# A change to a kernel

A Trainium2 kernel in Tile for eight cores. Each change is traced through the code before it is run; then its result is given, and at the end why.

## The inputs

From the reference program:

~~~python
kernel_name = 'mk_adaln_d1_jaxref_r4_26d60f'
~~~

The reference program's inputs, by name, type and shape, before any split over the cores:

~~~text
L0_attn_X: bfloat16 [2, 1024, 512]
L0_attn_W_in: bfloat16 [512, 1536]
L0_attn_b_in: bfloat16 [1536]
L0_attn_W_out: bfloat16 [512, 512]
L0_attn_b_out: bfloat16 [512]
L0_attn_gamma: bfloat16 [512]
L0_attn_beta: bfloat16 [512]
L0_ffn_gate_w: bfloat16 [512, 8]
L0_ffn_w_gate: bfloat16 [8, 512, 352]
L0_ffn_w_up: bfloat16 [8, 512, 352]
L0_ffn_w_down: bfloat16 [8, 352, 512]
L0_ffn_sw_gate: bfloat16 [512, 704]
L0_ffn_sw_up: bfloat16 [512, 704]
L0_ffn_sw_down: bfloat16 [704, 512]
L0_c: bfloat16 [2, 512]
L0_wmod: bfloat16 [512, 3072]
~~~

## The kernel

This version passes the check below. Parts that the changes do not touch are left out, as marked.

~~~python
import numpy as np
import ml_dtypes
import concourse.bass as bass
from concourse import mybir
from concourse.kernels.custom_comms.operand import DstId, remote_transfer
from concourse.libnrt import PhysicalAddress, get_dma_mask_from_physical, logical_to_physical_core_id
AF = mybir.ActivationFunctionType
ALU = mybir.AluOpType
F32 = mybir.dt.float32
BF = mybir.dt.bfloat16
U32 = mybir.dt.uint32
I32 = mybir.dt.int32
CAP = 64
GROUPS = [list(range(8))]
def input_shard_spec():
    return {
        "L0_attn_X": ("core_a", ("core_b", "hbm"), None),
        "L0_c": ("core_a", None),
    }
def _core_table():
    tab = np.zeros((8, 128, 544), np.float32)
    inv = 1.0 / 10000.0 ** (np.arange(0, 256, 2, dtype=np.float32) / np.float32(256))
    for r in range(8):
        for t in range(2):
            pos = (r % 4) * 256 + t * 128 + np.arange(128, dtype=np.float32)
            ang = (pos[:, None] * inv[None, :]).astype(np.float32)
            tab[r, :, t * 128 : (t + 1) * 128] = np.cos(ang)
            tab[r, :, 256 + t * 128 : 256 + (t + 1) * 128] = np.sin(ang)
        b = r // 4
        tab[r, :, 512 + 16 * b : 512 + 16 * b + 16] = 1.0
    return tab.astype(ml_dtypes.bfloat16)
def _shared_table():
    tab = np.zeros((128, 512), np.float32)
    tab[:, 0:128] = np.eye(128)
    tab[:, 128:256] = np.triu(np.ones((128, 128)), 1)
    tab[:, 256:384] = 1.0
    tab[:, 384:512] = np.arange(128)[None, :]
    return tab.astype(ml_dtypes.bfloat16)
def _pick_table():
    tab = np.zeros((20, 388), np.float32)
    for row in range(20):
        which = (0, 1, 2, 1, 2)[row // 4]
        tab[row, which * 128 : which * 128 + 128] = 1.0
        tab[row, 384 + row % 4] = 1.0
    return tab.astype(ml_dtypes.bfloat16)
def _route(rank_logical, logical, node):
    first = logical - logical % 8
    src = logical_to_physical_core_id(rank_logical, node, trn_type="TRN2")
    dst = logical_to_physical_core_id(first, node, trn_type="TRN2")
    return dst, get_dma_mask_from_physical(src, dst)
def kernel(tc, ins, outs):
    nc = tc.nc
    X, Win, b_in = ins["L0_attn_X"], ins["L0_attn_W_in"], ins["L0_attn_b_in"]
    Wout, b_out = ins["L0_attn_W_out"], ins["L0_attn_b_out"]
    gamma, beta = ins["L0_attn_gamma"], ins["L0_attn_beta"]
# ... lines 56 to 60 left out
    def sync_after(later, earlier):
        tc.add_manual_dep(
            later.ins, earlier.ins.name,
            mybir.DependencyInfo(mybir.DependencyClass.Sync, mybir.DependencyReason.DATA),
            reason="loads behind the exchange",
        )
    with (
        tc.sbuf_pool(name="w", bufs=1) as wp,
        tc.psum_pool(name="ps", bufs=4) as pp,
        tc.psum_pool(name="kv", bufs=4) as kvp,
    ):
        def bank(dt=F32):
            return pp.tile([128, 512 if dt == F32 else 1024], dt, tag="ps", name="ps")
        def kbank():
            return kvp.tile([128, 512], F32, tag="kv", name="kv")
        engs = {mybir.EngineType.PE, mybir.EngineType.Activation, mybir.EngineType.DVE, mybir.EngineType.Pool, mybir.EngineType.SP}
        with tc.sbuf_pool(name="a", bufs=1) as ap, tc.sbuf_pool(name="r", bufs=2) as rp, tc.manual_schedule(engines=engs):
            warm = ap.tile([1, 2], F32, name="warm")
            nc.vector.memset(warm[:], 0.0)
            nc.scalar.activation(warm[:, 1:2], warm[:, 0:1], AF.Silu)
            aall = ap.tile([128, 8, 4], F32, name="aall")
# ... lines 82 to 84 left out
            x = ap.tile([128, 2, 512], BF, name="x", tag="x")
            xv = X[0].rearrange("(t p) d -> p t d", p=128)
            cT = ap.tile([128, 4], BF, name="cT")
            nc.scalar.dma_start(out=cT[:], in_=c_in[0, :].rearrange("(p j) -> p j", j=4))
            for t in range(2):
                nc.sync.dma_start(out=x[:, t, :], in_=xv[:, t, :])
            sht = wp.tile([128, 512], BF, name="sht")
            nc.scalar.dma_start(out=sht[:], in_=sh_tab[:, :])
            gbr = ap.tile([12, 128], BF, name="gbr")
# ... lines 94 to 96 left out
            wms = [ap.tile([128, 4, n], BF, name=f"wm{i}", tag=f"wm{i}") for i, n in enumerate((1024, 512, 1024, 512))]
            wmo = (0, 1024, 1536, 2560)
            def wmcol(i):
                g = (0, 0, 1, 2, 2, 3)[i]
                return wms[g], i * 512 - wmo[g]
            wmv = wmod[:, :].rearrange("(p j) n -> p j n", j=4)
            for j in range(2):
                nc.sync.dma_start(out=wms[0][:, 2 * j : 2 * j + 2, :], in_=wmv[:, 2 * j : 2 * j + 2, 0:1024])
            winq = ap.tile([128, 4, 512], BF, name="winq", tag="winq")
            win = [ap.tile([128, 1024], BF, name=f"win{k}", tag=f"win{k}") for k in range(4)]
            winv = Win[:, :].rearrange("(k p) n -> p k n", p=128)
            nc.sync.dma_start(out=win[0][:], in_=winv[:, 0, 512:1536])
            nc.sync.dma_start(out=wms[1][:], in_=wmv[:, :, 1024:1536])
            for k in range(1, 4):
                nc.sync.dma_start(out=win[k][:], in_=winv[:, k, 512:1536])
            pid = nc.sync.partition_id()
            tab = ap.tile([128, 544], BF, name="tab")
            nc.sync.dma_start(out=tab[:], in_=core_tab[bass.ds(pid, 1), :, :].rearrange("o p n -> p (o n)"))
            nc.sync.dma_start(out=winq[:], in_=winv[:, :, 0:512])
            wout = ap.tile([128, 4, 512], BF, name="wout", tag="wout")
            nc.sync.dma_start(out=wout[:, 0:2, :], in_=Wout[0:256, :].rearrange("(p k) n -> p k n", k=2))
            nc.sync.dma_start(out=wout[:, 2:4, :], in_=Wout[256:512, :].rearrange("(k p) n -> p k n", p=128))
            nc.sync.dma_start(out=wms[2][:], in_=wmv[:, :, 1536:2560])
            late = []
            swg = wp.tile([128, 4, 1408], BF, name="swg")
            nc.sync.dma_start(out=swg[:, :, 0:704], in_=ins["L0_ffn_sw_gate"][:, :].rearrange("(k p) n -> p k n", p=128))
            swd = wp.tile([128, 6, 512], BF, name="swd")
            heat = ap.tile([128, 512], BF, name="heat")
            nc.vector.memset(heat[:], 0.0)
            nhalf = ap.tile([128, 2], F32, name="nhalf")
            nc.vector.memset(nhalf[:], -0.5)
            gbt = ap.tile([128, 4, 33], BF, name="gbt")
            nc.vector.memset(gbt[:], 0.0)
            inv512 = ap.tile([128, 1], BF, name="inv512")
            nc.vector.memset(inv512[:], 1.0 / 512)
            ms = ap.tile([128, 2, 34], BF, name="ms")
            nc.vector.memset(ms[:], 0.0)
            one4 = ap.tile([1, 132], BF, name="one4")
            nc.vector.memset(one4[:], 1.0)
            mrows = ap.tile([128, 256], BF, name="mrows")
            nc.vector.memset(mrows[:], 0.0)
            sbr = ap.tile([128, 1536], BF, name="sbr", tag="sbr")
            nc.gpsimd.memset(sbr[:], 0.0)
            pick = ap.tile([128, 388], BF, name="pick")
            nc.gpsimd.memset(pick[:], 0.0)
            blk = ap.tile([128, 4, 128], BF, name="blk")
            nc.vector.memset(blk[:], 0.0)
            ef = ap.tile([128, 8], F32, name="ef")
            nc.vector.memset(ef[:], float(np.e))
            def heater(n, hot=None):
                hot = hot or bank()
                for _ in range(n):
                    nc.tensor.matmul(hot[:], heat[:, 0:128], heat[:], start=True, stop=True)
            heater(10)
            nc.gpsimd.dma_start(out=sbr[33:34, :], in_=b_in[:].rearrange("(o n) -> o n", o=1))
            nc.gpsimd.dma_start(out=pick[0:20, :], in_=pick_tab[:, :])
            gw = ap.tile([128, 4, 8], BF, name="gw")
            nc.gpsimd.dma_start(out=gw[:], in_=ins["L0_ffn_gate_w"][:, :].rearrange("(k p) e -> p k e", p=128))
            cos = tab[:, 0:256].rearrange("p (t n) -> p t n", t=2)
            sin = tab[:, 256:512].rearrange("p (t n) -> p t n", t=2)
            amask = tab[:, 512:544].rearrange("p (s c) -> p s c", s=8)
            idb = sht[:, 0:128]
            onesb = sht[:, 256:384]
            cs = ap.tile([128, 4], BF, name="cs")
            nc.scalar.activation(cs[:], cT[:], AF.Silu)
            csr = ap.tile([128, 4, 128], BF, name="csr")
            nc.scalar.copy(csr[:], cs[:].rearrange("p (j o) -> p j o", o=1).broadcast_to([128, 4, 128]))
            def bcast(ps, i, js):
                w, o = wmcol(i)
                for j in js:
                    nc.tensor.matmul(ps[:], csr[:, j, :], w[:, j, o : o + 512], start=j == 0, stop=j == 3)
                return ps
            def cols(ps, off, i, js, first, last):
                w, o = wmcol(i)
                for j in js:
                    for q in range(4):
                        nc.tensor.matmul(ps[:, off + q : off + q + 1], w[:, j, o + q * 128 : o + q * 128 + 128], cs[:, j : j + 1], start=first and j == 0 and q == 0, stop=last and j == 3 and q == 3)
            def plus_one(ps, off):
                nc.tensor.matmul(ps[:, off : off + 4], one4[:, 0:128], one4[:, 128:132], start=False, stop=False)
            def rstd(mv, name):
                v = ap.tile([128, 2], F32, name=name + "v")
                r = ap.tile([128, 2], F32, name=name + "r")
                nc.vector.tensor_scalar(v[:], mv[:, :, 1], 1e-5, None, op0=ALU.add)
                nc.gpsimd.tensor_tensor(r[:], v[:], nhalf[:], op=ALU.pow)
                return r
            def stats(src, name):
                mv = ap.tile([128, 2, 2], F32, name=name + "mv")
                st = rp.tile([128, 2, 6], F32, name="st")
                for t in range(2):
                    nc.vector.bn_stats(st[:, t, :], src[:, t, :])
                for t in range(2):
                    nc.vector.bn_aggr(mv[:, t, :], st[:, t, :])
                return mv, rstd(mv, name)
            mv1, r1 = stats(x, "s1")
            pcol = bank()
            cols(pcol, 4, 1, (0, 1), True, False)
            cols(pcol, 0, 0, (0, 1), False, False)
            plus_one(pcol, 4)
            sb = [bank(), None]
            z = ap.tile([128, 2, 512], BF, name="z", tag="t2a")
            for t in range(2):
                nc.vector.tensor_scalar(z[:, t, :], x[:, t, :], mv1[:, t, 0:1], r1[:, t : t + 1], op0=ALU.subtract, op1=ALU.mult)
            nm1 = ap.tile([128, 2], F32, name="nm1")
            sd1 = ap.tile([128, 2], F32, name="sd1")
            nc.vector.scalar_tensor_tensor(sd1[:], mv1[:, :, 1], 1e-5, r1[:], op0=ALU.add, op1=ALU.mult)
            nc.vector.scalar_tensor_tensor(nm1[:], mv1[:, :, 0], -1.0, r1[:], op0=ALU.mult, op1=ALU.mult)
            hb = ap.tile([128, 2, 512], F32, name="hb", tag="t4a")
# ... lines 204 to 206 left out
            for kk in range(2):
                p = bank(BF)
                for t in range(2):
                    for k2 in range(2):
                        k = kk * 2 + k2
                        nc.tensor.transpose(p[:, k2 * 256 + t * 128 : k2 * 256 + t * 128 + 128], z[:, t, k * 128 : k * 128 + 128], idb)
                pz.append(p)
            heater(1, kbank())
            pgb = kvp.tile([128, 1024], BF, tag="kv", name="kv")
            nc.tensor.transpose(pgb[:, 0:12], gbr[:], idb[0:12, 0:12])
            cols(pcol, 4, 1, (2, 3), False, False)
            cols(pcol, 0, 0, (2, 3), False, True)
            heater(3, kbank())
            g32 = ap.tile([128, 12], F32, name="g32")
            nc.vector.tensor_copy(g32[:], pgb[:, 0:12])
            nc.gpsimd.tensor_scalar(gbt[:, :, 0], g32[:, 0:4], -1.0, None, op0=ALU.mult)
            nc.gpsimd.tensor_copy(gbt[:, :, 32], g32[:, 4:8])
            mc = ap.tile([128, 4, 4], F32, name="mc")
            pc2 = pcol[:, 0:8].rearrange("p (a k) -> p a k", a=2)
            nc.vector.tensor_tensor(mc[:, 2:4, :], pc2, g32[:, 0:4].rearrange("p (o k) -> p o k", o=1).broadcast_to([128, 2, 4]), op=ALU.mult)
            nc.vector.tensor_copy(mc[:, 0:2, :], pc2)
            hg = ap.tile([128, 4, 256], BF, name="hg", tag="t2d")
            hT = ap.tile([128, 4, 256], BF, name="hT", tag="t2c")
            def hmake(dst, a, b, k):
                src = pz[k // 2][:, (k % 2) * 256 : (k % 2) * 256 + 256]
                if k < 2:
                    nc.scalar.activation(dst[:, k, :], src, AF.Identity, bias=mc[:, b, k : k + 1], scale=mc[:, a, k : k + 1])
                else:
                    nc.vector.tensor_scalar(dst[:, k, :], src, mc[:, a, k : k + 1], mc[:, b, k : k + 1], op0=ALU.mult, op1=ALU.add)
            for k in range(4):
                hmake(hg, 3, 2, k)
            for k in range(4):
                hmake(hT, 1, 0, k)
            hsq = ap.tile([128, 4, 256], BF, name="hsq", tag="t2b")
            for k in (1, 0):
                nc.vector.tensor_tensor(hsq[:, 2 * k : 2 * k + 2, :], hT[:, 2 * k : 2 * k + 2, :], hT[:, 2 * k : 2 * k + 2, :], op=ALU.mult)
            kv = [[kbank() for _ in range(2)] for _ in range(2)]
            def split(ap2, i):
                return (
                    ap2[:, 512 * i : 512 * i + 256].rearrange("p (n e) -> p e n", e=2),
                    ap2[:, 512 * i + 256 : 512 * i + 512],
                )
            def sbrow(i, k):
                nc.tensor.matmul(sb[i][0:33, :], gbt[:, k, :], win[k][:, i * 512 : i * 512 + 512], start=k == 0, stop=k == 3)
            def kvmm(k, ts=(0, 1)):
                for t in ts:
                    for i in range(2):
                        for h, rhs in enumerate(split(win[k][:], i)):
                            nc.tensor.matmul(kv[t][i][:, h * 256 : h * 256 + 256], hg[:, k, t * 128 : t * 128 + 128], rhs, start=k == 0 and h == 0, stop=False)
            sb[1] = bank()
            sbrow(0, 0)
            sbrow(1, 0)
            kvmm(0)
            g12 = ap.tile([128, 2, 4], F32, name="g12")
            nc.gpsimd.tensor_tensor(g12[:, 1, :], mc[:, 0, :], g32[:, 8:12], op=ALU.add)
            psS = bank()
            for t in range(2):
                for m, src in ((0, hT), (1, hsq)):
                    for k2 in range(4):
                        nc.tensor.matmul(psS[:, 2 * m + t : 2 * m + t + 1], src[:, k2, t * 128 : t * 128 + 128], inv512[:], start=k2 == 0, stop=k2 == 3)
            s4 = ap.tile([128, 2, 2], F32, name="s4")
            nc.vector.tensor_copy(s4[:], psS[:, 0:4].rearrange("p (m t) -> p m t", m=2))
            msq = ap.tile([128, 2], F32, name="msq")
            nc.vector.tensor_tensor(msq[:], s4[:, 0, :], s4[:, 0, :], op=ALU.mult)
            var = ap.tile([128, 2], F32, name="var")
            nc.vector.scalar_tensor_tensor(var[:], s4[:, 1, :], 1e-5, msq[:], op0=ALU.add, op1=ALU.subtract)
            r2 = ap.tile([128, 2], F32, name="r2")
            nc.gpsimd.tensor_tensor(r2[:], var[:], nhalf[:], op=ALU.pow)
            nc.vector.tensor_copy(ms[:, :, 0], s4[:, 0, :])
            pga = bank()
            cols(pga, 0, 2, (0, 1, 2, 3), True, True)
            gcol = ap.tile([128, 4, 4], F32, name="gcol")
            nc.scalar.activation(gcol[:, 0, :], pga[:, 0:4], AF.Copy, scale=2.0)
            nc.scalar.activation(gcol[:, 2, :], pga[:, 0:4], AF.Abs, scale=2.0)
            ghl = ap.tile([128, 5, 4], BF, name="ghl")
            nc.gpsimd.tensor_scalar(gcol[:, 1, :], gcol[:, 0, :], 0.0, -0.5, op0=ALU.is_ge, op1=ALU.add)
            nc.gpsimd.tensor_scalar(gcol[:, 3, :], gcol[:, 2, :], 0.5, None, op0=ALU.max)
            nc.gpsimd.tensor_tensor(gcol[:, 2, :], gcol[:, 3, :], gcol[:, 1, :], op=ALU.mult)
            nc.gpsimd.tensor_copy(ghl[:, 0, :], gcol[:, 2, :])
            nc.gpsimd.tensor_tensor(g12[:, 0, :], mc[:, 1, :], gcol[:, 2, :], op=ALU.mult)
            nc.gpsimd.tensor_tensor(g12[:, 1, :], g12[:, 1, :], gcol[:, 2, :], op=ALU.mult)
            nc.gpsimd.tensor_copy(ghl[:, 1:3, :], g12[:])
            nc.gpsimd.tensor_tensor(ghl[:, 3:5, :], g12[:], ghl[:, 1:3, :], op=ALU.subtract)
            def ones_diag(ps, i):
                nc.tensor.matmul(ps[:], pick[:, i * 128 : i * 128 + 128], blk[:].rearrange("p k n -> p (k n)"), start=True, stop=True)
            nc.vector.tensor_tensor(ms[:, :, 32], var[:], r2[:], op=ALU.mult)
            nc.vector.tensor_tensor(ms[:, :, 33], var[:], r2[:], op=ALU.mult)
            sbrow(0, 1)
            sbrow(1, 1)
            kvmm(1)
            for k in (2, 3):
                sbrow(0, k)
                sbrow(1, k)
            psM = bank()
            for t in range(2):
                nc.tensor.matmul(psM[0:34, t * 128 : t * 128 + 128], ms[:, t, :], idb, start=True, stop=True)
            nc.scalar.copy(mrows[0:34, :], psM[0:34, 0:256])
            nc.scalar.copy(sbr[0:33, 512:1024], sb[0][0:33, :])
            nc.vector.tensor_copy(sbr[0:33, 1024:1536], sb[1][0:33, :])
            pgt = bank(BF)
            nc.tensor.transpose(pgt[0:20, 0:128], ghl[:].rearrange("p i k -> p (i k)"), idb)
            nc.vector.tensor_tensor(
                blk[0:20, :, :],
                pgt[0:20, 0:128].rearrange("p (o n) -> p o n", o=1).broadcast_to([20, 4, 128]),
                pick[0:20, 384:388].rearrange("p (k o) -> p k o", o=1).broadcast_to([20, 4, 128]),
                op=ALU.mult,
            )
            for t in range(2):
                if t == 1:
                    pgh = bank()
                    ones_diag(pgh, 0)
                kvmm(2, (t,))
                kvmm(3, (t,))
                for i in (1, 0):
                    for h, rhs in enumerate(split(sbr[:, :], 1 + i)):
                        nc.tensor.matmul(kv[t][i][:, h * 256 : h * 256 + 256], mrows[:, t * 128 : t * 128 + 128], rhs, start=False, stop=h == 1)
            base = ap.tile([128, 2, 512], F32, name="base", tag="base")
            woutg = ap.tile([128, 4, 512], BF, name="woutg", tag="woutg")
            gah = ap.tile([128, 512], BF, name="gah")
            def woutmake(c, eng):
                eng.tensor_tensor(woutg[:, c, :], wout[:, c, :], gah[:], op=ALU.mult)
            def based(t, step):
                if step == 0:
                    nc.vector.scalar_tensor_tensor(base[:, t, :], pG[0][:], sd1[:, t : t + 1], hb[:, t, :], op0=ALU.add, op1=ALU.mult)
                else:
                    nc.vector.scalar_tensor_tensor(base[:, t, :], pG[1][:], mv1[:, t, 0:1], base[:, t, :], op0=ALU.add, op1=ALU.add)
            sbq = bank()
            for k in range(4):
                nc.tensor.matmul(sbq[0:33, :], gbt[:, k, :], winq[:, k, :], start=k == 0, stop=k == 3)
            qT = ap.tile([128, 2, 256], BF, name="qT", tag="qT")
            qsl = [slice(0, 256, 2), slice(1, 256, 2), slice(256, 384), slice(384, 512)]
            pqs = [bank(), bank()]
            pG = [kbank(), kbank()]
            def qmm(c):
                for k in range(4):
                    nc.tensor.matmul(pqs[c // 2][:, (c % 2) * 256 : (c % 2) * 256 + 256], winq[:, k, qsl[c]], hg[:, k, :], start=k == 0 and c % 2 == 0, stop=False)
            def qfix(c):
                nc.tensor.matmul(pqs[c // 2][:, (c % 2) * 256 : (c % 2) * 256 + 256], sbr[:, qsl[c]], mrows[:], start=False, stop=c % 2 == 1)
            for c in range(2):
                qmm(c)
            psA = bank()
            nrm = ap.tile([128, 2, 2], F32, name="nrm")
            Ps, P1s, ws = [], [], []
            for t in range(2):
                ks = ap.tile([128, 2, 512], BF, name=f"ks{t}")
                nc.scalar.copy(ks[:, 1, :], kv[t][1][:])
                nc.vector.tensor_copy(ks[:, 0, :], kv[t][0][:])
                for i in (1, 0):
                    junk = rp.tile([128, 512], BF, name="junk")
                    nc.scalar.activation(junk[:], ks[:, i, :], AF.Square, scale=2.0 if i == 0 else 1.0, accum_out=nrm[:, t, i : i + 1])
                U = rp.tile([128, 2, 128], BF, name="U")
                W = rp.tile([128, 2, 128], BF, name="W")
                P = ap.tile([128, 512], BF, name=f"P{t}")
                P1 = ap.tile([128, 128], BF, name=f"P1{t}")
                cb2 = cos[:, t : t + 1, :].broadcast_to([128, 2, 128])
                sb2 = sin[:, t : t + 1, :].broadcast_to([128, 2, 128])
                nc.vector.tensor_tensor(U[:], ks[:, :, 0:128], cb2, op=ALU.mult)
                nc.vector.tensor_tensor(W[:], ks[:, :, 128:256], sb2, op=ALU.mult)
# ... lines 365 to 367 left out
                nP1 = ap.tile([128, 128], BF, name=f"nP1{t}")
                nc.vector.scalar_tensor_tensor(nP1[:], U[:, 0, :], -1.0, U[:, 1, :], op0=ALU.mult, op1=ALU.mult)
                w = ap.tile([128, 1], BF, name=f"w{t}")
                pr = rp.tile([128, 1], F32, name="pr")
                nc.gpsimd.tensor_tensor(pr[:], nrm[:, t, 0:1], nrm[:, t, 1:2], op=ALU.mult)
                nc.gpsimd.tensor_tensor(w[:], pr[:], nhalf[:, 0:1], op=ALU.pow)
                if t == 1:
                    nc.scalar.copy(sbr[0:33, 0:512], sbq[0:33, :])
                    nc.scalar.copy(gah[:], pgh[:])
                    woutmake(0, nc.gpsimd)
                acc_terms = [
                    (0, P1[:], w[:, 0:1]), (1, P[:, 0:128], w[:, 0:1]), (1, P[:, 128:256], w[:, 0:1]),
                    (2, P[:, 256:384], w[:, 0:1]), (3, P[:, 384:512], w[:, 0:1]), (1, nP1[:], w[:, 0:1]),
                ]
                for i, (c, l, r) in enumerate(acc_terms):
                    nc.tensor.matmul(psA[:, c : c + 1], l, r, start=t == 0 and i == 0, stop=t == 1 and i == 5)
            amine = ap.tile([128, 4], F32, name="amine")
            acopy = nc.vector.tensor_scalar(amine[:], psA[:, 0:4], 0.125, None, op0=ALU.add)
            cc.remote_dma_broadcast_einops(aall[:], amine[:], remote_sem=recv, repeat="R p f -> S p R f")
            cc.wait_inc(recv, 16, acquire=[aall[:]])
            coll.__exit__(None, None, None)
            woutmake(1, nc.vector)
            woutmake(2, nc.vector)
            woutmake(3, nc.vector)
            qfix(0)
            qfix(1)
            nc.scalar.copy(qT[:], pqs[0][:].rearrange("p (a n) -> p a n", a=2))
            ones_diag(pG[0], 1)
            qmm(2)
            qmm(3)
            qfix(2)
            qfix(3)
            ones_diag(pG[1], 2)
            gsd = ap.tile([128, 512], F32, name="gsd", tag="t2b")
            nc.scalar.activation(gsd[:], pG[0][:], AF.Identity, bias=sd1[:, 1:2])
            nc.gpsimd.tensor_tensor(base[:, 1, :], gsd[:], hb[:, 1, :], op=ALU.mult)
            wgua = wp.tile([128, 8, 4, 704], BF, name="wgua")
            wdna = wp.tile([128, 8, 3, 512], BF, name="wdna")
            swu = ins["L0_ffn_sw_up"][:, :].rearrange("(k p) n -> p k n", p=128)
            late.append(nc.sync.dma_start(out=swg[:, :, 768:1408], in_=swu[:, :, 0:640]))
            sync_after(late[0], acopy)
            nc.sync.dma_start(out=swg[:, :, 704:768], in_=swu[:, :, 640:704])
            nc.sync.dma_start(out=swd[:, 0:5, :], in_=ins["L0_ffn_sw_down"][0:640, :].rearrange("(k p) n -> p k n", p=128))
            nc.sync.dma_start(out=swd[64:128, 5, :], in_=ins["L0_ffn_sw_down"][640:704, :])
            wgu, wdn = [], []
            for e in range(8):
                g, d = wgua[:, e, :, :], wdna[:, e, :, :]
                nc.sync.dma_start(out=g[:, :, 0:352], in_=ins["L0_ffn_w_gate"][e].rearrange("(k p) n -> p k n", p=128))
                nc.sync.dma_start(out=g[:, :, 352:704], in_=ins["L0_ffn_w_up"][e].rearrange("(k p) n -> p k n", p=128))
                wgu.append(g)
                wdn.append(d)
                if e == 3:
                    nc.sync.dma_start(out=wms[3][:], in_=wmv[:, :, 2560:3072])
            for e in range(8):
                nc.sync.dma_start(out=wdn[e][:, 0:2, :], in_=ins["L0_ffn_w_down"][e, 0:256, :].rearrange("(k p) n -> p k n", p=128))
                nc.sync.dma_start(out=wdn[e][32:128, 2, :], in_=ins["L0_ffn_w_down"][e, 256:352, :])
            heater(3)
            am = ap.tile([128, 8, 4], F32, name="am")
            nc.vector.tensor_tensor(am[:], aall[:], amask, op=ALU.mult)
            A = ap.tile([128, 4], F32, name="A")
            nc.vector.tensor_reduce(A[:], am[:].rearrange("p s c -> p c s"), axis=mybir.AxisListType.X, op=ALU.add)
            qa = ap.tile([128, 4, 256], BF, name="qa", tag="qa")
            for c in range(2):
                nc.vector.tensor_scalar(qa[:, c, :], qT[:, c, :], A[:, c : c + 1], None, op0=ALU.mult)
            for c in range(2):
                nc.scalar.activation(qa[:, 2 + c, :], pqs[1][:, c * 256 : c * 256 + 256], AF.Copy, scale=A[:, 2 + c : 3 + c])
            gmn = ap.tile([128, 512], F32, name="gmn", tag="t2d")
            nc.scalar.activation(gmn[:], pG[1][:], AF.Identity, bias=mv1[:, 1, 0:1])
            nc.gpsimd.tensor_tensor(base[:, 1, :], base[:, 1, :], gmn[:], op=ALU.add)
            based(0, 0)
            based(0, 1)
            x2 = wp.tile([128, 2, 512], F32, name="x2")
            pys = []
            for t in range(2):
                py = bank()
                for c in range(4):
                    nc.tensor.matmul(py[:], qa[:, c, t * 128 : t * 128 + 128], woutg[:, c, :], start=c == 0, stop=c == 3)
                pys.append(py)
            pcol2 = bank()
            cols(pcol2, 4, 4, (0, 1, 2, 3), True, False)
            plus_one(pcol2, 4)
            cols(pcol2, 0, 3, (0, 1, 2, 3), False, True)
            mc2 = ap.tile([128, 2, 4], F32, name="mc2")
            heater(5)
            jx = ap.tile([128, 512], BF, name="jx")
            sq = ap.tile([128, 2], F32, name="sq")
            xs = ap.tile([128, 2], F32, name="xs")
            m3 = ap.tile([128, 2], F32, name="m3")
            v3 = ap.tile([128, 2], F32, name="v3")
            r3 = ap.tile([128, 2], F32, name="r3")
            nmr = ap.tile([128, 2], F32, name="nmr")
            for t in range(2):
                nc.vector.scalar_tensor_tensor(x2[:, t, :], pys[t][:], r2[:, t : t + 1], base[:, t, :], op0=ALU.mult, op1=ALU.add, accum_out=xs[:, t : t + 1])
                nc.scalar.activation(jx[:], x2[:, t, :], AF.Square, scale=float(512**-0.5), accum_out=sq[:, t : t + 1])
            nc.scalar.copy(mc2[:], pcol2[:, 0:8].rearrange("p (a k) -> p a k", a=2))
            for t in range(2):
                c = slice(t, t + 1)
                nc.gpsimd.tensor_scalar(m3[:, c], xs[:, c], 1.0 / 512, None, op0=ALU.mult)
                nc.vector.scalar_tensor_tensor(v3[:, c], xs[:, c], -(512.0**-2), xs[:, c], op0=ALU.mult, op1=ALU.mult)
                nc.vector.scalar_tensor_tensor(v3[:, c], sq[:, c], 1e-5, v3[:, c], op0=ALU.add, op1=ALU.add)
                nc.gpsimd.tensor_tensor(r3[:, c], v3[:, c], nhalf[:, c], op=ALU.pow)
            gw32 = ap.tile([128, 4, 8], F32, name="gw32")
            nc.gpsimd.tensor_tensor(gw32[:], gw[:], mc2[:, 1, :].rearrange("p (k o) -> p k o", o=1).broadcast_to([128, 4, 8]), op=ALU.mult)
            gwhl = ap.tile([128, 4, 16], BF, name="gwhl")
            nc.gpsimd.tensor_copy(gwhl[:, :, 0:8], gw32[:])
            nc.gpsimd.tensor_tensor(gwhl[:, :, 8:16], gw32[:], gwhl[:, :, 0:8], op=ALU.subtract)
            sbb = ap.tile([128, 4, 128], BF, name="sbb")
            nc.gpsimd.tensor_copy(sbb[:], mc2[:, 0, :].rearrange("p (k o) -> p k o", o=1).broadcast_to([128, 4, 128]))
            z32 = ap.tile([128, 2, 512], F32, name="z32", tag="t4a")
            zh = ap.tile([128, 2, 512], BF, name="zh", tag="t2a")
            zl = ap.tile([128, 2, 512], BF, name="zl", tag="t2b")
            zhT = ap.tile([128, 4, 256], BF, name="zhT", tag="t2c")
            zlT = ap.tile([128, 4, 256], BF, name="zlT", tag="t2d")
            h2T = wp.tile([128, 4, 256], BF, name="h2T")
            def transp(src):
                ps2 = [bank(BF), bank(BF)]
                for t in range(2):
                    for k in range(4):
                        o = (k % 2) * 256 + t * 128
                        nc.tensor.transpose(ps2[k // 2][:, o : o + 128], src[:, t, k * 128 : k * 128 + 128], idb)
                return ps2
# ... lines 489 to 502 left out
            gts = wp.tile([128, 6, 256], BF, name="gts")
            nc.gpsimd.memset(gts[0:64, 5, :], 0.0)
            nc.gpsimd.memset(swd[0:64, 5, :], 0.0)
            gbv = wp.tile([128, 512], F32, name="gbv")
            def half(ps, w, off):
                for k in (2, 3, 0, 1):
                    nc.tensor.matmul(ps, w[:, k, off : off + 128], h2T[:, k, :], start=k == 2, stop=k == 1)
            sgo = {}
            def shared_mm(j):
                pg = kbank()
                sg = rp.tile([128, 256], BF, name="sgs")
                if j < 5:
                    half(pg[:, 0:256], swg, j * 128)
                    half(pg[:, 256:512], swg, 768 + j * 128)
                    nc.scalar.activation(sg[:], pg[:, 0:256], AF.Silu)
                else:
                    half(pg[:, 0:256], swg, 640)
                    nc.scalar.activation(sg[64:128, :], pg[0:64, 0:256], AF.Silu)
                sgo[j] = sg, pg
            def shared_mul(j):
                sg, pg = sgo[j]
                if j < 5:
                    nc.vector.tensor_tensor(gts[:, j, :], sg[:], pg[:, 256:512], op=ALU.mult)
                else:
                    nc.vector.tensor_tensor(gts[64:128, 5, :], sg[64:128, :], pg[64:128, 0:256], op=ALU.mult)
            def shared(j):
                shared_mm(j)
                shared_mul(j)
# ... lines 531 to 547 left out
            h2 = ap.tile([128, 2, 512], BF, name="h2", tag="qT")
# ... lines 549 to 553 left out
            lg = ap.tile([128, 2, 8], F32, name="lg")
            mx = ap.tile([128, 2, 8], F32, name="mx")
            ix = ap.tile([128, 2, 8], U32, name="ix")
            ixf = ap.tile([128, 2, 2], F32, name="ixf")
            dl = ap.tile([128, 2, 8], F32, name="dl")
            ex = ap.tile([128, 2, 8], F32, name="ex")
            sm = ap.tile([128, 2], F32, name="sm")
            rs = ap.tile([128, 2], F32, name="rs")
            tw = ap.tile([128, 2, 2], F32, name="tw")
            oh = ap.tile([128, 2, 2, 8], BF, name="oh")
            ohw = ap.tile([128, 2, 2, 8], F32, name="ohw")
            sel = ap.tile([128, 2, 8], BF, name="sel")
            posm = ap.tile([128, 2, 8], BF, name="posm")
# ... lines 567 to 592 left out
            G = ap.tile([128, 8, 2, CAP], BF, name="G", tag="qa")
            def places_of(t):
                nc.vector.tensor_tensor(
                    G[:, :, t, :],
                    sht[:, 385 : 385 + CAP].rearrange("p (o c) -> p o c", o=1).broadcast_to([128, 8, CAP]),
                    posm[:, t, :].rearrange("p (e o) -> p e o", o=1).broadcast_to([128, 8, CAP]),
                    op=ALU.is_equal,
                )
# ... lines 601 to 606 left out
            def shdown(h, t, j):
                nc.tensor.matmul(places[h][t][0][:, 0:256], gts[:, j, t * 128 : t * 128 + 128], swd[:, j, h * 256 : h * 256 + 256], start=j == 0, stop=False)
# ... lines 609 to 611 left out
            xg = ap.tile([128, 4, 8, 2, CAP], BF, name="xg", tag="wm2")
# ... lines 613 to 625 left out
            cmax = ap.tile([128, 1], F32, name="cmax")
            over = ap.tile([128, 1], I32, name="over")
            nc.vector.tensor_reduce(cmax[:], ppos[:, 16:32], axis=mybir.AxisListType.X, op=ALU.max)
            nc.vector.tensor_scalar(over[:], cmax[:], float(CAP) + 0.5, None, op0=ALU.is_gt)
            comb = ap.tile([128, 2, 8], BF, name="comb")
# ... lines 631 to 640 left out
            gx = [ap.tile([128, 4, 3, 128], BF, name=f"gx{i}", tag=tg) for i, tg in enumerate(("wout", "woutg"))]
            starts = [0, 128, 224]
            def gateup(e):
                pg, pu = bank(), bank()
                for p, off in ((pg, 0), (pu, 352)):
                    for i, st in enumerate(starts):
                        for k in range(4):
                            nc.tensor.matmul(p[:, i * 128 : i * 128 + 128], wgu[e][:, k, off + st : off + st + 128], xg[:, k, e, :, :], start=i == 0 and k == 0, stop=i == 2 and k == 3)
                sg = rp.tile([128, 384], BF, name="sgx")
                nc.scalar.activation(sg[:], pg[:, 0:384], AF.Silu)
                nc.vector.tensor_tensor(gx[e // 4][:, e % 4, :, :].rearrange("p i c -> p (i c)"), sg[:], pu[:, 0:384], op=ALU.mult)
            gateup(0)
            gateup(1)
            S = [ap.tile([128, 8, 128], BF, name=f"S{t}", tag=f"win{2 + t}") for t in range(2)]
# ... lines 655 to 662 left out
            wsl = ap.tile([128, 8], F32, name="wsl")
# ... lines 664 to 672 left out
            gs = ap.tile([128, 512], F32, name="gs", tag="gs")
            gm = ap.tile([128, 512], F32, name="gm", tag="gm")
# ... lines 675 to 679 left out
            with tc.If(flag > 0, preferred_fallthrough_block=False):
                comb2 = ap.tile([128, 2, 8], F32, name="comb2")
                nc.vector.scalar_tensor_tensor(comb2[:], posm[:], float(CAP) + 0.5, comb[:], op0=ALU.is_gt, op1=ALU.mult)
                with tc.For_i(0, 8) as e:
                    gd2 = ap.tile([128, 3, 256], BF, name="gd2", tag="t2a")
                    for i, st in enumerate(starts):
# ... lines 686 to 690 left out
                        sd = rp.tile([128, 256], BF, name="sd", tag="sgs")
                        nc.scalar.activation(sd[:], pd[:, 0:256], AF.Silu)
                        nc.vector.tensor_tensor(gd2[:, i, :], sd[:], pd[:, 256:512], op=ALU.mult)
                    for t in range(2):
# ... lines 695 to 698 left out
                        yd = ap.tile([128, 512], F32, name="yd", tag="t2b")
# ... lines 700 to 702 left out
            fins = [ap.tile([128, t1 - t0, 256], BF, name=f"fin{n}") for n, (t0, t1, h) in enumerate(pieces)]
            gaths = [ap.tile([128, 8, t1 - t0, 256], BF, name=f"gath{n}", tag=g) for n, ((t0, t1, h), g) in enumerate(zip(pieces, ("wm0", "wm1", "wm3")))]
            ov = out[:, :, :].rearrange("b s d -> (b s) d").rearrange("(r t p) d -> p r t d", r=8, t=2)
            with tc.collective(replica_groups=GROUPS, shared_outs=[g[:] for g in gaths], sems=3) as cc:
                yall = [ap.tile([128, 8, 256], BF, name=f"y{h}", tag=tg) for h, tg in enumerate(("winq", "base"))]
                def down(e, h):
                    py2 = bank()
                    for i in range(3):
                        nc.tensor.matmul(py2[:, 0:256], gx[e // 4][:, e % 4, i, :], wdn[e][:, i, h * 256 : h * 256 + 256], start=i == 0, stop=i == 2)
                    y = yall[h][:, e, :]
                    nc.scalar.activation(y, py2[:, 0:256], AF.Copy, scale=wsl[:, e : e + 1])
                    return y
                def scatter(y, e, h, t):
                    b, o = places[h][t]
                    nc.tensor.matmul(b[:, o : o + 256], S[t][:, e, :], y, start=False, stop=e == 7)
                def finish(h, t):
                    b, o = places[h][t]
                    cs_ = slice(h * 256, h * 256 + 256)
                    tmp = rp.tile([128, 256], F32, name="tmp")
                    nc.vector.tensor_tensor(tmp[:], b[:, o : o + 256], gbv[:, cs_], op=ALU.mult)
                    nc.vector.tensor_tensor(fins[h + h * t][:, t * (1 - h), :], tmp[:], x2[:, t, cs_], op=ALU.add)
# ... lines 724 to 768 left out
~~~

## The check

Each version is built for the chip and then run in the instruction-level simulator with its race detector on. The run must end, and the outputs must be finite and agree with the reference within bounds. A version can fail by a data race, a semaphore race, a deadlock, NaN or inf, wrong values, a read of memory that it has not written, or a refusal by the build. The simulator fills memory that was never written with NaN and refuses most reads of bytes that still belong to an earlier tile. Tile gives a tile its slot at its first write; tiles of one tag take their slots in the order in which the code first writes them, while other ready work may be reordered; a deadlock over slots is found when the kernel is built.

## Change 1, to the kernel above

~~~diff
--- before.py
+++ after.py
@@ -106,9 +106,9 @@
             win = [ap.tile([128, 1024], BF, name=f"win{k}", tag=f"win{k}") for k in range(4)]
             winv = Win[:, :].rearrange("(k p) n -> p k n", p=128)
             nc.sync.dma_start(out=win[0][:], in_=winv[:, 0, 512:1536])
-            nc.sync.dma_start(out=wms[1][:], in_=wmv[:, :, 1024:1536])
             for k in range(1, 4):
                 nc.sync.dma_start(out=win[k][:], in_=winv[:, k, 512:1536])
+            nc.sync.dma_start(out=wms[1][:], in_=wmv[:, :, 1024:1536])
             pid = nc.sync.partition_id()
             tab = ap.tile([128, 544], BF, name="tab")
             nc.sync.dma_start(out=tab[:], in_=core_tab[bass.ds(pid, 1), :, :].rearrange("o p n -> p (o n)"))
@@ -125,18 +125,17 @@
             nc.vector.memset(heat[:], 0.0)
             nhalf = ap.tile([128, 2], F32, name="nhalf")
             nc.vector.memset(nhalf[:], -0.5)
-            gbt = ap.tile([128, 4, 33], BF, name="gbt")
-            nc.vector.memset(gbt[:], 0.0)
+            gbt = ap.tile([128, 4, 2], BF, name="gbt")
             inv512 = ap.tile([128, 1], BF, name="inv512")
             nc.vector.memset(inv512[:], 1.0 / 512)
-            ms = ap.tile([128, 2, 34], BF, name="ms")
+            ms = ap.tile([128, 2, 4, 32], BF, name="ms")
             nc.vector.memset(ms[:], 0.0)
             one4 = ap.tile([1, 132], BF, name="one4")
             nc.vector.memset(one4[:], 1.0)
             mrows = ap.tile([128, 256], BF, name="mrows")
-            nc.vector.memset(mrows[:], 0.0)
-            sbr = ap.tile([128, 1536], BF, name="sbr", tag="sbr")
-            nc.gpsimd.memset(sbr[:], 0.0)
+            sbc = ap.tile([128, 3, 4, 32], BF, name="sbc")
+            nc.gpsimd.memset(sbc[:], 0.0)
+            sbT = ap.tile([128, 3, 128], BF, name="sbT")
             pick = ap.tile([128, 388], BF, name="pick")
             nc.gpsimd.memset(pick[:], 0.0)
             blk = ap.tile([128, 4, 128], BF, name="blk")
@@ -148,7 +147,8 @@
                 for _ in range(n):
                     nc.tensor.matmul(hot[:], heat[:, 0:128], heat[:], start=True, stop=True)
             heater(10)
-            nc.gpsimd.dma_start(out=sbr[33:34, :], in_=b_in[:].rearrange("(o n) -> o n", o=1))
+            brow = ap.tile([6, 256], BF, name="brow")
+            nc.gpsimd.dma_start(out=brow[:], in_=b_in[:].rearrange("(r n) -> r n", n=256))
             nc.gpsimd.dma_start(out=pick[0:20, :], in_=pick_tab[:, :])
             gw = ap.tile([128, 4, 8], BF, name="gw")
             nc.gpsimd.dma_start(out=gw[:], in_=ins["L0_ffn_gate_w"][:, :].rearrange("(k p) e -> p k e", p=128))
@@ -192,7 +192,6 @@
             cols(pcol, 4, 1, (0, 1), True, False)
             cols(pcol, 0, 0, (0, 1), False, False)
             plus_one(pcol, 4)
-            sb = [bank(), None]
             z = ap.tile([128, 2, 512], BF, name="z", tag="t2a")
             for t in range(2):
                 nc.vector.tensor_scalar(z[:, t, :], x[:, t, :], mv1[:, t, 0:1], r1[:, t : t + 1], op0=ALU.subtract, op1=ALU.mult)
@@ -214,13 +213,22 @@
             heater(1, kbank())
             pgb = kvp.tile([128, 1024], BF, tag="kv", name="kv")
             nc.tensor.transpose(pgb[:, 0:12], gbr[:], idb[0:12, 0:12])
+            qsl = [slice(0, 256, 2), slice(1, 256, 2), slice(256, 384), slice(384, 512)]
+            for c, cut in enumerate((slice(0, 256, 2), slice(1, 256, 2), slice(0, 128), slice(128, 256))):
+                nc.tensor.transpose(pgb[:, 12 + 6 * c : 18 + 6 * c], brow[:, cut], idb[0:6, 0:6])
             cols(pcol, 4, 1, (2, 3), False, False)
             cols(pcol, 0, 0, (2, 3), False, True)
             heater(3, kbank())
             g32 = ap.tile([128, 12], F32, name="g32")
             nc.vector.tensor_copy(g32[:], pgb[:, 0:12])
+            bcol = ap.tile([128, 3, 4], F32, name="bcol")
             nc.gpsimd.tensor_scalar(gbt[:, :, 0], g32[:, 0:4], -1.0, None, op0=ALU.mult)
-            nc.gpsimd.tensor_copy(gbt[:, :, 32], g32[:, 4:8])
+            nc.gpsimd.tensor_copy(gbt[:, :, 1], g32[:, 4:8])
+            for h in range(2):
+                nc.vector.tensor_copy(
+                    bcol[:, :, 2 * h : 2 * h + 2].rearrange("p i c -> p c i"),
+                    pgb[:, 12 + 12 * h : 24 + 12 * h].rearrange("p (c i w) -> p c i w", c=2, w=2)[:, :, :, h],
+                )
             mc = ap.tile([128, 4, 4], F32, name="mc")
             pc2 = pcol[:, 0:8].rearrange("p (a k) -> p a k", a=2)
             nc.vector.tensor_tensor(mc[:, 2:4, :], pc2, g32[:, 0:4].rearrange("p (o k) -> p o k", o=1).broadcast_to([128, 2, 4]), op=ALU.mult)
@@ -246,16 +254,28 @@
                     ap2[:, 512 * i : 512 * i + 256].rearrange("p (n e) -> p e n", e=2),
                     ap2[:, 512 * i + 256 : 512 * i + 512],
                 )
-            def sbrow(i, k):
-                nc.tensor.matmul(sb[i][0:33, :], gbt[:, k, :], win[k][:, i * 512 : i * 512 + 512], start=k == 0, stop=k == 3)
+            pC = bank()
+            def crows(k):
+                for i in range(2):
+                    for c in range(4):
+                        w = win[k][:, i * 512 + qsl[c].start : i * 512 + qsl[c].stop : qsl[c].step or 1]
+                        o = (i * 4 + c) * 2
+                        nc.tensor.matmul(pC[:, o : o + 2], w, gbt[:, k, :], start=k == 0 and o == 0, stop=k == 3 and o == 14)
+            def crow_evac(ps, i0, n):
+                p4 = ps[:, 0 : 8 * n].rearrange("p (i c w) -> p i c w", i=n, c=4)
+                nc.vector.tensor_copy(sbc[:, i0 : i0 + n, :, 0], p4[:, :, :, 0])
+                nc.vector.tensor_tensor(sbc[:, i0 : i0 + n, :, 1], p4[:, :, :, 1], bcol[:, i0 : i0 + n, :], op=ALU.add)
+            def crow_turn(i0, n):
+                pt = bank(BF)
+                for i in range(n):
+                    nc.tensor.transpose(pt[:, i * 128 : i * 128 + 128], sbc[:, i0 + i, :, :].rearrange("p c w -> p (c w)"), idb)
+                return pt
             def kvmm(k, ts=(0, 1)):
                 for t in ts:
                     for i in range(2):
                         for h, rhs in enumerate(split(win[k][:], i)):
                             nc.tensor.matmul(kv[t][i][:, h * 256 : h * 256 + 256], hg[:, k, t * 128 : t * 128 + 128], rhs, start=k == 0 and h == 0, stop=False)
-            sb[1] = bank()
-            sbrow(0, 0)
-            sbrow(1, 0)
+            crows(0)
             kvmm(0)
             g12 = ap.tile([128, 2, 4], F32, name="g12")
             nc.gpsimd.tensor_tensor(g12[:, 1, :], mc[:, 0, :], g32[:, 8:12], op=ALU.add)
@@ -272,7 +292,32 @@
             nc.vector.scalar_tensor_tensor(var[:], s4[:, 1, :], 1e-5, msq[:], op0=ALU.add, op1=ALU.subtract)
             r2 = ap.tile([128, 2], F32, name="r2")
             nc.gpsimd.tensor_tensor(r2[:], var[:], nhalf[:], op=ALU.pow)
-            nc.vector.tensor_copy(ms[:, :, 0], s4[:, 0, :])
+            nc.vector.tensor_copy(ms[:, :, :, 0], s4[:, 0, :].rearrange("p (t o) -> p t o", o=1).broadcast_to([128, 2, 4]))
+            dev = ap.tile([128, 2], F32, name="dev")
+            nc.vector.tensor_tensor(dev[:], var[:], r2[:], op=ALU.mult)
+            nc.vector.tensor_copy(ms[:, :, :, 1], dev[:].rearrange("p (t o) -> p t o", o=1).broadcast_to([128, 2, 4]))
+            crows(1)
+            kvmm(1)
+            crows(2)
+            kvmm(2, (0,))
+            crows(3)
+            crow_evac(pC, 1, 2)
+            psM = bank()
+            for t in range(2):
+                nc.tensor.matmul(psM[:, t * 128 : t * 128 + 128], ms[:, t, :, :].rearrange("p c w -> p (c w)"), idb, start=True, stop=True)
+            nc.scalar.copy(mrows[:], psM[:, 0:256])
+            kvmm(3, (0,))
+            pt = crow_turn(1, 2)
+            nc.scalar.copy(sbT[:, 1:3, :], pt[:, 0:256].rearrange("p (i n) -> p i n", i=2))
+            kvmm(2, (1,))
+            def kvfix(t):
+                for i in (1, 0):
+                    for c in range(4):
+                        rows = slice(32 * c, 32 * c + 32)
+                        nc.tensor.matmul(kv[t][i][:, c * 128 : c * 128 + 128], mrows[rows, t * 128 : t * 128 + 128], sbT[rows, 1 + i, :], start=False, stop=c == 3)
+            kvfix(0)
+            kvmm(3, (1,))
+            kvfix(1)
             pga = bank()
             cols(pga, 0, 2, (0, 1, 2, 3), True, True)
             gcol = ap.tile([128, 4, 4], F32, name="gcol")
@@ -289,37 +334,6 @@
             nc.gpsimd.tensor_tensor(ghl[:, 3:5, :], g12[:], ghl[:, 1:3, :], op=ALU.subtract)
             def ones_diag(ps, i):
                 nc.tensor.matmul(ps[:], pick[:, i * 128 : i * 128 + 128], blk[:].rearrange("p k n -> p (k n)"), start=True, stop=True)
-            nc.vector.tensor_tensor(ms[:, :, 32], var[:], r2[:], op=ALU.mult)
-            nc.vector.tensor_tensor(ms[:, :, 33], var[:], r2[:], op=ALU.mult)
-            sbrow(0, 1)
-            sbrow(1, 1)
-            kvmm(1)
-            for k in (2, 3):
-                sbrow(0, k)
-                sbrow(1, k)
-            psM = bank()
-            for t in range(2):
-                nc.tensor.matmul(psM[0:34, t * 128 : t * 128 + 128], ms[:, t, :], idb, start=True, stop=True)
-            nc.scalar.copy(mrows[0:34, :], psM[0:34, 0:256])
-            nc.scalar.copy(sbr[0:33, 512:1024], sb[0][0:33, :])
-            nc.vector.tensor_copy(sbr[0:33, 1024:1536], sb[1][0:33, :])
-            pgt = bank(BF)
-            nc.tensor.transpose(pgt[0:20, 0:128], ghl[:].rearrange("p i k -> p (i k)"), idb)
-            nc.vector.tensor_tensor(
-                blk[0:20, :, :],
-                pgt[0:20, 0:128].rearrange("p (o n) -> p o n", o=1).broadcast_to([20, 4, 128]),
-                pick[0:20, 384:388].rearrange("p (k o) -> p k o", o=1).broadcast_to([20, 4, 128]),
-                op=ALU.mult,
-            )
-            for t in range(2):
-                if t == 1:
-                    pgh = bank()
-                    ones_diag(pgh, 0)
-                kvmm(2, (t,))
-                kvmm(3, (t,))
-                for i in (1, 0):
-                    for h, rhs in enumerate(split(sbr[:, :], 1 + i)):
-                        nc.tensor.matmul(kv[t][i][:, h * 256 : h * 256 + 256], mrows[:, t * 128 : t * 128 + 128], rhs, start=False, stop=h == 1)
             base = ap.tile([128, 2, 512], F32, name="base", tag="base")
             woutg = ap.tile([128, 4, 512], BF, name="woutg", tag="woutg")
             gah = ap.tile([128, 512], BF, name="gah")
@@ -330,20 +344,30 @@
                     nc.vector.scalar_tensor_tensor(base[:, t, :], pG[0][:], sd1[:, t : t + 1], hb[:, t, :], op0=ALU.add, op1=ALU.mult)
                 else:
                     nc.vector.scalar_tensor_tensor(base[:, t, :], pG[1][:], mv1[:, t, 0:1], base[:, t, :], op0=ALU.add, op1=ALU.add)
-            sbq = bank()
+            pCq = bank()
             for k in range(4):
-                nc.tensor.matmul(sbq[0:33, :], gbt[:, k, :], winq[:, k, :], start=k == 0, stop=k == 3)
+                for c in range(4):
+                    nc.tensor.matmul(pCq[:, 2 * c : 2 * c + 2], winq[:, k, qsl[c]], gbt[:, k, :], start=k == 0 and c == 0, stop=k == 3 and c == 3)
             qT = ap.tile([128, 2, 256], BF, name="qT", tag="qT")
-            qsl = [slice(0, 256, 2), slice(1, 256, 2), slice(256, 384), slice(384, 512)]
             pqs = [bank(), bank()]
             pG = [kbank(), kbank()]
             def qmm(c):
                 for k in range(4):
                     nc.tensor.matmul(pqs[c // 2][:, (c % 2) * 256 : (c % 2) * 256 + 256], winq[:, k, qsl[c]], hg[:, k, :], start=k == 0 and c % 2 == 0, stop=False)
             def qfix(c):
-                nc.tensor.matmul(pqs[c // 2][:, (c % 2) * 256 : (c % 2) * 256 + 256], sbr[:, qsl[c]], mrows[:], start=False, stop=c % 2 == 1)
-            for c in range(2):
-                qmm(c)
+                nc.tensor.matmul(pqs[c // 2][:, (c % 2) * 256 : (c % 2) * 256 + 256], sbT[32 * c : 32 * c + 32, 0, :], mrows[32 * c : 32 * c + 32, :], start=False, stop=c % 2 == 1)
+            qmm(0)
+            pgt = bank(BF)
+            nc.tensor.transpose(pgt[0:20, 0:128], ghl[:].rearrange("p i k -> p (i k)"), idb)
+            nc.vector.tensor_tensor(
+                blk[0:20, :, :],
+                pgt[0:20, 0:128].rearrange("p (o n) -> p o n", o=1).broadcast_to([20, 4, 128]),
+                pick[0:20, 384:388].rearrange("p (k o) -> p k o", o=1).broadcast_to([20, 4, 128]),
+                op=ALU.mult,
+            )
+            pgh = bank()
+            ones_diag(pgh, 0)
+            qmm(1)
             psA = bank()
             nrm = ap.tile([128, 2, 2], F32, name="nrm")
             Ps, P1s, ws = [], [], []
@@ -372,7 +396,9 @@
                 nc.gpsimd.tensor_tensor(pr[:], nrm[:, t, 0:1], nrm[:, t, 1:2], op=ALU.mult)
                 nc.gpsimd.tensor_tensor(w[:], pr[:], nhalf[:, 0:1], op=ALU.pow)
                 if t == 1:
-                    nc.scalar.copy(sbr[0:33, 0:512], sbq[0:33, :])
+                    crow_evac(pCq, 0, 1)
+                    ptq = crow_turn(0, 1)
+                    nc.scalar.copy(sbT[:, 0, :], ptq[:, 0:128])
                     nc.scalar.copy(gah[:], pgh[:])
                     woutmake(0, nc.gpsimd)
                 acc_terms = [
~~~

### Trace

**Step 1. The hunks in order.**
- Loads: the `wms[1]` load moves behind `win[1..3]` on the sync queue.
- Constants: `gbt` becomes [128,4,2] with no memset. `ms` becomes [128,2,4,32]. The `mrows` memset goes. `sbr` is replaced by `sbc` [128,3,4,32] (memset) and `sbT` [128,3,128] (no memset).
- Bias: `brow` [6,256] replaces row 33 of `sbr`.
- `sb = [bank(), None]` goes, removing one tile of tag "ps".
- `pgb` gets four more transposes, in columns 12 to 35. `bcol` reads them.
- `sbrow` becomes `crows`, `crow_evac` and `crow_turn`, with banks `pC` and `pt`.
- The `ms` fills, `psM`, `kvmm` and the new `kvfix` move ahead of `pga`. The old block goes.
- Query part: `pCq` replaces `sbq`, `qfix` takes 32 rows, and `pgt`/`pgh` move between `qmm(0)` and `qmm(1)`.
- In the t == 1 trip: `crow_evac(pCq, 0, 1)`, `ptq`, and a copy to `sbT[:, 0, :]`.

**Step 2. Does the moved load starve a reader?** `wmcol(2)` gives g = 1, so `wms[1]` is read by `cols(pga, 0, 2, ...)`. The earlier `cols(pcol, ...)` calls use i = 0 and 1, both g = 0. Tile orders the read behind the DMA. Nothing is lost here.

**Step 3. Is anything read before it is written?** `gbt` has two columns: `gbt[:, :, 0]` and `gbt[:, :, 1]` are both written on gpsimd before `crows(0)`. `mrows[:]` is written whole by `nc.scalar.copy(mrows[:], psM[:, 0:256])`. `psM` gets all 128 output partitions for both t, because the flattened `ms` has 4 × 32 = 128 columns, memset and then filled in columns 0 and 1. `sbc` is memset before `crow_evac` fills w = 0 and 1. `sbT[:, 1:3, :]` comes from `pt[:, 0:256]`, two full transposes. `sbT[:, 0, :]` is filled in the t == 1 trip, before `qfix(0)`. Every byte has a writer.

**Step 4. Is the bias indexing right?** 1536 / 256 = 6 rows, so row r = 2i + w. For c = 0 and 1 the cuts are even and odd columns, written to `pgb[:, 12:18]` and `18:24`. For h = 0 the view (c, i, w) with w = 0 picks the lower halves, which hold the interleaved part. For h = 1, columns 24 to 35 with w = 1 pick the upper halves, cut at 0:128 and 128:256. `qsl` has the same order. Each bf16 transpose output has 6 elements and starts at byte 24, 36, 48 or 60. These are even runs on 4-byte boundaries, the case in which the Trainium skill's PSUM page says every element lands at its own address. The identity is `idb[0:6, 0:6]`, which matches the 6 partitions.

**Step 5. Do the groups in `pC` accumulate correctly?** `start=k == 0 and o == 0` clears the bank's bits once. Then o = 2, 4, ..., 14 find their bits clear and overwrite at k = 0. For k = 1, 2, 3 they add. The last trip, k = 3 and o = 14, carries `stop`. `pCq` repeats this with c = 0..3. The slice for i = 1, c = 1 is 513:768:2, giving 128 columns, so it is legal.

**Step 6. Is the algebra kept?** Rows 32c and 32c+1 of `mrows` hold the mean and the deviation; rows 32c and 32c+1 of `sbT` hold minus gamma·W, and beta·W plus the bias. Other rows are zero on both sides. Chunk c of `kv[t][i]`, columns 128c to 128c+127, follows `split`: even, odd, then the upper half in two parts. The correction has the right numbers, provided the writes land.

**Step 7. Do the "ps" slots run out?** Four slots exist. Early on: heater, `pcol`, `pz[0]`, `pz[1]`; then `pC` takes the heater's slot. `psS` can take the slot of `pcol` after `mc`. `psM`, `pt` and `pga` follow after `hmake` and the evacuations. Later: `pCq`, `pqs[0]`, `pgt`, `pgh` are four. `psA` follows `pgt`, read by the `blk` product. At t == 1, `crow_evac(pCq, 0, 1)` stands before `ptq`, so `pCq` is free for it. `pqs[1]` is first written in `qmm(2)`, after `pgh` was read into `gah`. No cycle shows.

**Step 8. What do the new 32-row matmuls do to a bank?** The lines are:

`rows = slice(32 * c, 32 * c + 32)`

`nc.tensor.matmul(kv[t][i][:, c * 128 : c * 128 + 128], mrows[rows, t * 128 : t * 128 + 128], sbT[rows, 1 + i, :], start=False, stop=c == 3)`

Trip t = 0, i = 1: c = 0 has operands starting at partition 0, so row tile 0. c = 1 starts at 32, c = 2 at 64, and c = 3 at 96. All four outputs span partitions 0 to 127, hence all four quadrants, and all lie in one tile `kv[0][1]`: 512 fp32 = 2 KiB, one bank. Bytes 0–511, 512–1023, 1024–1535 and 1536–2047 are disjoint, but the bank is the same. Trip i = 0 repeats it on `kv[0][0]`; `kvfix(1)` repeats it on `kv[1][1]` and `kv[1][0]`.

Can the four run at once? The TensorE page states that a K = 32 matmul whose operands start at 32i takes row group i, and that matmuls on distinct row groups run concurrently, starting about 4 ns apart. Each streams 128 columns, much longer than that, so the four overlap.

**Step 9. Does anything order them?** They stand back to back on the tensor queue. No instruction of another engine lies between c = 0 and c = 3, so no wait is called for. They complete in program order, but that order does not keep their writes apart in time. The PSUM page says that different row tiles may not access one bank at the same time, that software must synchronize them, and that disjoint columns still collide; with 4 or more fp32 columns it reports error 1004. Here there are 128 columns. Tile gives two TensorE instructions of one tensor queue order only, which does not cover row tiles. The suspicion is not closed: this is a bank conflict.

**Step 10. `qfix`.** `qfix(0)` uses rows 0:32 and `qfix(1)` rows 32:64, back to back, both into the bank of `pqs[0]`; `qfix(2)` and `qfix(3)` use rows 64:96 and 96:128 into `pqs[1]`. It is the same conflict, met later. The full-height matmuls before them use the whole array and are a separate matter.

**Step 11. Forecast.** Shapes, initialisation, accumulation flags and slots hold on the printed lines. Some lines are left out, but none of them lies between the four matmuls of one `kvfix` trip. The first fault should be met at `kvfix(0)`, i = 1, between c = 0 and c = 1: two TensorE writes from different row tiles into one bank with nothing to hold them apart. That is on every schedule, since they are adjacent on one in-order queue. The expected report is a PSUM bank conflict from the race check. The remaining doubt is whether the simulator models row-tile overlap.

Verdict before the run: it fails with a data race (chance of passing: 24 in 100).

### Result

The version failed with a data race.

~~~text
concourse.bass_interp.WorkerRaceCondition: Worker process crashed during simulation: 1 (exit code 1), 2 (exit code 1), 3 (exit code 1), 4 (exit code 1), 5 (exit code 1), 6 (exit code 1), 7 (exit code 1), 8 (exit code 1)
Worker 1 raised bass_rust.PsumBankConflict: PSUM bank conflict (core 0): PE WRITE(kv_298) and the earlier PE WRITE(kv_298) both use PSUM bank 4, partitions 0-31, and nothing orders them: the earlier instruction is PE instruction #282 and engine PE is only synchronized with PE instructions through #272. PSUM collision: two Tensor Engine matmuls from different row tiles (stationary operands at SBUF partitions 0 and 32, tiling mode 32x128) write the same PSUM bank quadrant (partitions 0-127 and 0-127) without ordering. The PE array runs different row tiles of one tiling mode concurrently; on trn2 [cut]
Prior Instruction I-403 :  PE Matmult wait:S[Activation_88]>=11 out=[dt.float32@kv_298_set:[[512, 128], [1, 128]]] in=[dt.bfloat16@sbT_171_set+256:[[384, 32], [1, 128]], dt.bfloat16@mrows_168_set:[[256, 32], [1, 128]]] start_tensor_calc=False stop_tensor_calc=False tile_size=(32, 128) tile_position=(0, 0) ldweights=False  layer=timed_kernel
Current Instruction I-404 :  PE Matmult out=[dt.float32@kv_298_set+128:[[512, 128], [1, 128]]] in=[dt.bfloat16@sbT_171_set+12544:[[384, 32], [1, 128]], dt.bfloat16@mrows_168_set+8192:[[256, 32], [1, 128]]] start_tensor_calc=False stop_tensor_calc=False tile_size=(32, 128) tile_position=(32, 0) ldweights=False  layer=timed_kernel
Prior Instruction Traceback:
File "kernel.py", line 318, in kernel
kvfix(0)
File "kernel.py", line 317, in kvfix
nc.tensor.matmul(kv[t][i][:, c * 128 : c * 128 + 128], mrows[rows, t * 128 : t * 128 + 128], sbT[rows, 1 + i, :], start=False, stop=c == 3)
~~~

## Trying a fix

Steps 8 and 9 found it: `kvfix(0)`, I-403 (row tile 0) and I-404 (row tile 32), both `kv_298`, bank 4. `qfix` (step 10) repeats it. A repair needs full-height contractions; zeroing the other chunks' rows in `mrows` serves both, keeping the column-wise rows. The message is cut.

~~~diff
--- before.py
+++ after.py
@@ -133,5 +133,6 @@
             one4 = ap.tile([1, 132], BF, name="one4")
             nc.vector.memset(one4[:], 1.0)
-            mrows = ap.tile([128, 256], BF, name="mrows")
+            mrows = ap.tile([128, 4, 256], BF, name="mrows")
+            nc.vector.memset(mrows[:], 0.0)
             sbc = ap.tile([128, 3, 4, 32], BF, name="sbc")
             nc.gpsimd.memset(sbc[:], 0.0)
@@ -306,5 +307,6 @@
             for t in range(2):
                 nc.tensor.matmul(psM[:, t * 128 : t * 128 + 128], ms[:, t, :, :].rearrange("p c w -> p (c w)"), idb, start=True, stop=True)
-            nc.scalar.copy(mrows[:], psM[:, 0:256])
+            for c in range(4):
+                nc.scalar.copy(mrows[32 * c : 32 * c + 32, c, :], psM[32 * c : 32 * c + 32, 0:256])
             kvmm(3, (0,))
             pt = crow_turn(1, 2)
@@ -314,6 +316,5 @@
                 for i in (1, 0):
                     for c in range(4):
-                        rows = slice(32 * c, 32 * c + 32)
-                        nc.tensor.matmul(kv[t][i][:, c * 128 : c * 128 + 128], mrows[rows, t * 128 : t * 128 + 128], sbT[rows, 1 + i, :], start=False, stop=c == 3)
+                        nc.tensor.matmul(kv[t][i][:, c * 128 : c * 128 + 128], mrows[:, c, t * 128 : t * 128 + 128], sbT[:, 1 + i, :], start=False, stop=c == 3)
             kvfix(0)
             kvmm(3, (1,))
@@ -356,5 +357,5 @@
                     nc.tensor.matmul(pqs[c // 2][:, (c % 2) * 256 : (c % 2) * 256 + 256], winq[:, k, qsl[c]], hg[:, k, :], start=k == 0 and c % 2 == 0, stop=False)
             def qfix(c):
-                nc.tensor.matmul(pqs[c // 2][:, (c % 2) * 256 : (c % 2) * 256 + 256], sbT[32 * c : 32 * c + 32, 0, :], mrows[32 * c : 32 * c + 32, :], start=False, stop=c % 2 == 1)
+                nc.tensor.matmul(pqs[c // 2][:, (c % 2) * 256 : (c % 2) * 256 + 256], sbT[:, 0, :], mrows[:, c, :], start=False, stop=c % 2 == 1)
             qmm(0)
             pgt = bank(BF)
~~~

Every correction matmul now spans all 128 rows, so no two row tiles meet in a bank. Block c of `mrows` is zero outside rows 32c to 32c+31, and `sbT` is written on all partitions, so the sums stay. `mrows` grows by 1536 bytes per partition; about 840 were saved against the original, so SBUF must hold some 700 more. The left-out lines hide the total, and a later fault may have been masked; both risks look modest. Chance of passing: 85 in 100.

The patched version passed the check.

The pass confirms that full-height correction matmuls leave no conflict the check can see, in `kvfix` or `qfix`, and that the larger `mrows` fits in SBUF. The patched version was not run on a chip. The patch cures the fault. The try says that a repair needs full-height contractions, which is too strong: a wait for each earlier row tile's matmul before the next one, or a PSUM bank for each row tile with the parts summed afterwards, would also keep the writes apart. The patch gives up the 32-row contractions and the overlap of their row tiles; the `crows` form stays. The `qfix` hunk was not tested alone.

## Why change 1 failed

The deciding rule is in the Trainium skill's PSUM page: row tiles of one tiling mode run concurrently and may not write one bank × quadrant unordered. Disjoint columns do not help, and tensor queue order does not cover it. Before the change, the correction multiplied full-height `mrows` and `sbr`, which is one row tile.

The fault is real on a chip too: the page reports error 1004 measured at 4 or more fp32 columns per matmul; these have 128.

The trace in hindsight. The forecast was right. Steps 8 and 9 decided it: row groups from start partitions, one bank, queue order insufficient. The run settles the doubt in step 11 about whether row-tile overlap is modelled.

Step 7 holds on the printed lines. The four slots hold `pCq`, `pqs[0]`, `pgt` and `pgh` when `psA` is first written, in the t == 0 trip (`start=t == 0 and i == 0`) and so before `ptq`. In the printed order only `pgt` has had its last read by then, in the `blk` product, so `psA` can follow it, and `ptq` can take the slot of `pCq` after `crow_evac(pCq, 0, 1)`.

Step 10's second conflict, in `qfix`, was never reached by a run; the patched version has removed it with `mrows[:, c, :]`.

To carry over. When matmuls take partition slices that put them in different row tiles of one tiling mode, here slices starting at 0, 32, 64 and 96, check whether any two of them with nothing but queue order between them write the same PSUM bank and quadrant: tensor queue order does not keep different row tiles apart, even on disjoint columns.
